# A change to a kernel

A Trainium2 kernel in raw Bass. Each change is traced through the code before it is run; then its result is given, and at the end why.

## The inputs

From the reference program:

~~~python
kernel_name = 'mk_vit_tower_d1_tok_img1024_r4_061dac'
~~~

The reference program's inputs, by name, type and shape:

~~~text
x: float32 [32, 3, 96, 96]
L0_tok_W: float32 [256, 768]
L0_tok_b: float32 [256]
L0_tok_cls_token: float32 [1, 1, 256]
L0_tok_pos_enc: float32 [1, 37, 256]
L0_attn_Wq: float32 [256, 256]
L0_attn_Wk: float32 [256, 256]
L0_attn_Wo: float32 [256, 256]
L0_attn_U_b: float32 [256, 64]
L0_attn_V_b: float32 [256, 64]
L0_attn_W_b: float32 [256, 64]
L0_attn_bias_b: float32 [256]
L0_attn_U_t: float32 [256, 64]
L0_attn_V_t: float32 [256, 64]
L0_attn_W_t: float32 [256, 64]
L0_attn_X_t: float32 [256, 64]
L0_attn_bias_t: float32 [256]
L0_attn_alpha: float32 []
L0_ffn_w_router: float32 [256, 8]
L0_ffn_b_router: float32 [8]
L0_ffn_w1: float32 [8, 256, 1024]
L0_ffn_b1: float32 [8, 1024]
L0_ffn_w2: float32 [8, 1024, 256]
L0_ffn_b2: float32 [8, 256]
~~~

## The kernel

This version passes the check below. Parts that the changes do not touch are left out, as marked.

~~~python
import concourse.bass as bass
from concourse import mybir
from contextlib import ExitStack
import numpy as np
B, CH, IMG, PATCH = 32, 3, 96, 16
NP_ = IMG // PATCH
T = NP_ * NP_ + 1
N = B * T
D = 256
KD = D // 128
R = 64
NE, F = 8, 1024
KF = F // 128
CAP = max(1, int(1.25 * N / NE))
SLOT_TILES = 2
PAIRS = KF // 2
SL = CAP + CAP % 2
ST = 96
SIZES = [min(ST, SL - s * ST) for s in range(SLOT_TILES)]
TT = 128
NT = -(-N // TT)
LAST = N - (NT - 1) * TT
KP = CH * PATCH * PATCH // 128
GROUPS = [(0, 3), (3, 3), (6, 2), (8, 2)]
HELD = 1
BRIDGES = {('slots', 0): 2}
WARM_UP = 6
CHOICES = [(0, 6), (6, 4)]
ENDS = [0] + [-(-(t0 + n) * TT // T) for t0, n in GROUPS[:2]] + [B]
PATCHES = list(zip(ENDS[:-1], ENDS[1:]))
NP2 = T - 1
FIRST = PATCHES[0][1] * NP2
PIECES = [(0, 1), (1, 3), (3, KP)]
SPLIT = (1, 2)
PARTED = (0, 1)
INSIDE = KP // 2 - 1
GROUP = max(n for _, n in GROUPS) * TT
EVEN = max(GROUPS[g][1] for g in PARTED) * TT
WIDE = max(PATCHES[g][1] - PATCHES[g][0] for g in SPLIT) * NP2
EPS = 1e-5
VECS = T + 4
READ = NE + 1
FLOOR = -87.5
SC = NE * SLOT_TILES
PARTS = 3
ID_SUM = 2
ID_PARTS = ID_SUM + 1
EVEN_ROWS = 16
NOWHERE = 1000.0
def layout(*widths):
    ends = np.cumsum(widths)
    return [slice(int(e - w), int(e)) for w, e in zip(widths, ends)]
C_ID, C_SCALE, C_NEG, C_IOTA, C_IDS, C_TRASH, C_EPS = layout(128, T, TT, SL + 1, ID_SUM * NT, SC, 1)
A_WQ, A_WK, A_WO, A_V, A_W, A_U, A_X = layout(KD * D, KD * D, KD * D, *(4 * [KD * 2 * R]))
# ... lines 55 to 68 left out
def even_runs(rows):
    whole = rows // EVEN_ROWS * EVEN_ROWS
    return [(0, whole), (whole, rows)] if whole < rows else [(0, rows)]
def blocks(a):
    return a.reshape(-1, 128, a.shape[-1]).transpose(1, 0, 2).reshape(128, -1)
def vit_block(nc, first, patches, const, vectors, attn, w1, w2, b2_rows, xrows, out):
    f32r = mybir.dt.float32r
    f32, bf16, i32, u32 = mybir.dt.float32, mybir.dt.bfloat16, mybir.dt.int32, mybir.dt.uint32
    ALU, ACT, AX = mybir.AluOpType, mybir.ActivationFunctionType, mybir.AxisListType
    with ExitStack() as ctx:
        def sb(name, shape, dt=f32):
            return ctx.enter_context(nc.sbuf_tensor(name, shape, dt))
        def sem(name):
            return ctx.enter_context(nc.semaphore(name))
# ... lines 83 to 88 left out
        eps_col = cst[:, C_EPS]
        def wide(ap, k=KD):
            return ap.rearrange("p (k n) -> p k n", k=k)
        def grid(row, tiles, k, n, p=TT):
            return row.rearrange("p (a b n) -> p a b n", a=1, b=1).broadcast_to((p, tiles, k, n))
        def spread(per_choice, tiles, n, p=TT):
            return per_choice.rearrange("p t (k a) -> p t k a", a=1).broadcast_to((p, tiles, 2, n))
# ... lines 96 to 101 left out
        att = sb("att", [128, A_X.stop])
# ... lines 103 to 106 left out
        patch_t = sb("patch_t", [128, KP * (B * NP2 - FIRST)])
        split = [sb(f"split{i}", [128, max(KF * D, KP * width)], f32r) for i, width in enumerate((D, D, WIDE, WIDE))]
        tok_h, tok_l = (wide(t[:, 0:KP * D], KP) for t in split[:2])
        patch_h, patch_l = (wide(t[:, 0:KP * WIDE], KP) for t in split[2:])
        w2_h, w2_l = ([wide(split[i][:, 0:KF * D], KF) for i in pair] for pair in ((0, 2), (1, 3)))
        h_t = sb("h_t", [128, KD, N])
        h2_t = sb("h2_t", [128, KD, N])
        xn_t = [sb(f"xn_t{q}", [128, KD, GROUP]) for q in range(2)]
# ... lines 115 to 119 left out
        h2 = sb("h2", [TT, NT, D])
        onehot = sb("onehot", [TT, NT, SL])
        rows_in = [sb(f"rows_in{q}", [ST, SLOT_TILES, D]) for q in range(2)]
        def held(i, k):
            return first_t[:, :, :].rearrange("p k d -> p (k d)")[:, i * SL:(i + k) * SL].rearrange("p (k s) -> p k s", k=k)
        hid, buf_t = held(0, KF), [held(KF, KD), held(KF + KD, KD)]
        hid_hl = sb("hid_hl", [128, KF, 2, SL], f32r)
        flat_parts = hid_hl[:, :, :, :].rearrange("p f a s -> p (f a s)")
        xn_parts = {0: [wide(flat_parts[:, i * KD * EVEN:(i + 1) * KD * EVEN]) for i in range(2)],
                    1: [wide(t[:, :, :].rearrange("p k n -> p (k n)")[:, 0:KD * EVEN]) for t in (patch_h, patch_l)]}
        out_t, out_low = held(KF + 2 * KD, KD), held(KF + 3 * KD, KD)
        out_s = [sb(f"out_s{q}", [ST, SLOT_TILES, D]) for q in range(2)]
        w1_s = [wide(w, KD) for w in (sb("w1_even", [128, KD * F])[:, :], patch_t[:, 0:KD * F])]
        w2_s = [wide(w, KF) for w in (sb("w2_even", [128, KF * D])[:, :], patch_t[:, KD * F:KD * F + KF * D])]
        m_a = sb("m_a", [128, KD, 2 * R])
        m_c = sb("m_c", [128, KD, 2 * R])
        m_h, m_l = (sb(n, [128, 3, KD, 2 * R], f32r) for n in ("m_h", "m_l"))
        uw = sb("uw", [128, D])
        u_scale = sb("u_scale", [128, 1])
        bias_s = sb("bias_s", [128, KD])
        bias_o = sb("bias_o", [128, KD])
        table = sb("table", [128, KD, T])
        wr_c = sb("wr_c", [128, KD, READ])
        read_s = sb("read_s", [TT, NT, READ])
        squares = sb("squares", [TT, NT])
        mean_mat = sb("mean_mat", [128, 128])
# ... lines 146 to 186 left out
        ps = ctx.enter_context(nc.psum_tensor("ps", [128, 8 * 512], f32))
        def bank(b):
            return ps[:, b * 512:(b + 1) * 512]
        MARKS_BANK = 6
        DOWN_BANKS = (4, 7)
# ... lines 192 to 199 left out
        patch_used = sem("patch_used")
        psum_filled = sem("psum_filled")
        dve_drained = sem("dve_drained")
        act_drained = sem("act_drained")
        dve_step = sem("dve_step")
        var_ready, std_ready = sem("var_ready"), sem("std_ready")
        means_read, squared = sem("means_read"), sem("squared")
        stats1_ready, stats2_ready = sem("stats1_ready"), sem("stats2_ready")
        rows_stored = [sem(f"rows_stored{g}") for g in range(len(GROUPS))]
        out_stored = sem("out_stored")
        added = sem("added")
        out_free = sem("out_free")
        below_ready, exp_ready = sem("below_ready"), sem("exp_ready")
        coef_ready = sem("coef_ready")
        chosen_ready = sem("chosen_ready")
        w1_in = [sem(f"w1_in{q}") for q in range(2)]
        w2_in = [sem(f"w2_in{q}") for q in range(2)]
        onehot_ready, picked = sem("onehot_ready"), sem("picked")
        places_known, rows_marked = sem("places_known"), sem("rows_marked")
        marks_ready, marks_looked, src_ready, dst_ready = (
            sem(n) for n in ("marks_ready", "marks_looked", "src_ready", "dst_ready"))
        gathered = [sem(f"gathered{q}") for q in range(2)]
        in_turned, buf_ready, half_ready = sem("in_turned"), sem("buf_ready"), sem("half_ready")
        up_done, hid_ready, down_done, out_t_ready = (
            sem(n) for n in ("up_done", "hid_ready", "down_done", "out_t_ready"))
        out_turned, out_s_ready = sem("out_turned"), sem("out_s_ready")
        logits_read, biases_ready = sem("logits_read"), sem("biases_ready")
        slots_known = sem("slots_known")
        w2_high, w2_split = sem("w2_high"), sem("w2_split")
        hid_high, hid_split, low_read = sem("hid_high"), sem("hid_split"), sem("low_read")
        prepared = sem("prepared")
        last_b2_in = sem("last_b2_in")
        A, B_, C, E = range(len(GROUPS))
        UNITS = [("proj", A, 0), ("mac", 0, 2), ("uw", 0, 1), ("norm1", A, 0), ("proj", B_, 3), ("norm1", B_, 3),
                 ("xn_t", A, 1), ("proj", C, 2), ("a", A, 0), ("norm1", C, 1), ("xn_t", B_, 3), ("zc", A, 2),
                 ("zc", B_, 3), ("xn_t", C, 1), ("a", B_, 2), ("norm1", E, 1), ("zc", C, 3), ("y", A, 0), ("y", B_, 2),
                 ("xn_t", E, 1), ("norm2", A, 0), ("zc", E, 1), ("a", E, 3), ("norm2", B_, 2), ("a", C, 1), ("y", E, 3),
                 ("y", C, 1), ("norm2", E, 3), ("norm2", C, 1), ("slots", 0, 0), ("pick", 0, 2), ("slots", 1, 0),
                 ("pick", 1, 2)]
        PLACE = {(kind, n): u for u, (kind, n) in enumerate(unit[:2] for unit in UNITS if unit[0] != "pick")}
        PICK_SLOT = 2
        DVE_ORDER = [("proj", A), ("uw", 0), ("proj", B_), ("stats1", B_), ("xn_low", A), ("rstd1", B_), ("proj", C),
# ... lines 242 to 245 left out
        ACT_ORDER = [("mac", 0), ("root1", A), ("norm1", A), ("xn_high", A), ("m_high", 0), ("root1", B_), ("norm1", B_),
# ... lines 247 to 250 left out
        POOL_ORDER = (A, B_, C)
        EARLY = [("stats1", A), ("rstd1", A)]
        LAST_READ = {"proj": "proj", "uw": "uw", "zc": "sums", "a": "prod", "y": "add_up", "slots": "count",
                     "mac": "mac", "norm1": "norm1"}
        def last_read(kind, n):
            if kind == "xn_t":
                return ("xn_low", n) if n in PARTED else ("xn_copy", n)
            if kind == "norm2":
                return max(("rows2", n), ("keep2", n), key=ACT_ORDER.index)
            return LAST_READ[kind], n
        READS = [last_read(kind, n) for kind, n, _ in UNITS if kind != "pick"]
        READS += [step for step in ACT_ORDER if step[0] in ("rows2", "keep2") and step not in READS]
        DVE_READS = [step for step in DVE_ORDER if step in READS]
        ACT_READS = [step for step in ACT_ORDER if step in READS]
        def drained(eng, kind, n):
            done(eng, last_read(kind, n))
        def done(eng, step):
            if step in DVE_READS:
                eng.wait_ge(dve_drained, DVE_READS.index(step) + 1)
            else:
                eng.wait_ge(act_drained, ACT_READS.index(step) + 1)
        def nth(order, kinds, step):
            return [s for s in (EARLY if order is DVE_ORDER else []) + order if s[0] in kinds].index(step) + 1
        def slot(kind, n):
            s = next(unit[2] for unit in UNITS if unit[:2] == (kind, n))
            return ps[:, s * 1024:(s + 1) * 1024]
        def slots_at(n):
            return slot("slots", n)[0:TT, 0:CHOICES[n][1] * NE]
        pick_slot = wide(ps[:, PICK_SLOT * 1024:(PICK_SLOT + 1) * 1024])[:, :, 0:SL]
        def filled(eng, kind, n):
            eng.wait_ge(psum_filled, PLACE[kind, n] + 1)
            return slots_at(n) if kind == "slots" else slot(kind, n)
        def rows_of(t):
            return TT if t < NT - 1 else LAST
        def patch_cols(g):
            a, b = PATCHES[g]
            return KP * (a * NP2 - FIRST), KP * (b * NP2 - FIRST)
        def tile_parts(a, b):
            return [(TT, a, b)] if b < NT else [(TT, a, NT - 1), (LAST, NT - 1, NT)]
        def group_cols(g):
            t0, n = GROUPS[g]
            return t0 * TT, min(N, (t0 + n) * TT)
        def group_width(g):
            c0, c1 = group_cols(g)
            return c1 - c0
        def patch_width(g):
            return (PATCHES[g][1] - PATCHES[g][0]) * NP2
        def raw_patches(g):
            return wide(patch_t[:, slice(*patch_cols(g))], KP)
        block = ctx.enter_context(nc.Block())
        @block.sync
        def _(sp):
            for i, (a, b) in enumerate(PIECES):
                w = D + FIRST
                sp.dma_start(first_t[:, a:b].rearrange("p k d -> p (k d)"), first[:, a * w:b * w]).then_inc(first_in[i], 16)
            sp.dma_start(vecs[:, :], vectors).then_inc(vec_in, 16)
            sp.dma_start(att[:, :], attn).then_inc(attn_in, 16)
            for g in range(1, len(PATCHES)):
                c0, c1 = patch_cols(g)
                sp.dma_start(patch_t[:, c0:c1], patches[:, c0:c1]).then_inc(patch_in[g], 16)
                if g == 1:
                    sp.dma_start(cst[:, :], const).then_inc(const_in, 16)
            def load_w1(e, q):
                sp.dma_start(w1_s[q], w1[e].rearrange("(k p) f -> p k f", p=128)).then_inc(w1_in[q], 16)
            def load_w2(e, q):
                sp.dma_start(w2_s[q], w2[e].rearrange("(k p) d -> p k d", p=128)).then_inc(w2_in[q], 16)
            for e in range(2):
                if e == 1:
                    sp.wait_ge(psum_filled, PLACE["proj", len(PATCHES) - 1] + 1)
                load_w1(e, e)
                load_w2(e, e)
            sp.wait_ge(pool_set, 2)
            for s, size in enumerate(SIZES):
                sp.dma_start(out[N + s * ST:N + s * ST + size], zeros[0:size, :]).then_inc(out_stored, 16)
            def store_rows(dram, rows, t0, n, stored):
                whole = n - (t0 + n == NT)
                for a, b in even_runs(TT):
                    sp.dma_start(dram[t0 * TT:(t0 + whole) * TT].rearrange("(t p) d -> p t d", p=TT)[a:b],
                                 rows[a:b, t0:t0 + whole]).then_inc(stored, 16)
                if whole < n:
                    for a, b in even_runs(LAST):
                        sp.dma_start(dram[N - LAST + a:N - LAST + b], rows[a:b, NT - 1]).then_inc(stored, 16)
            for step in ACT_ORDER:
                if step[0] == "rows2":
                    done(sp, step)
                    store_rows(xrows, xn, *GROUPS[step[1]], rows_stored[step[1]])
                elif step[0] == "keep2":
                    done(sp, step)
                    store_rows(out, h2, *GROUPS[step[1]], out_stored)
            sp.wait_ge(gathered[1], 16 * SLOT_TILES)
            for n in range(len(GROUPS)):
                drained(sp, "a", n)
            sp.dma_start(last_b2, b2_rows).then_inc(last_b2_in, 16)
            with sp.Fori(0, NE // 2 - 1) as i:
                for q in range(2):
                    e = 2 * i + q + 2
                    sp.wait_ge(up_done, (e - 1) * PAIRS)
                    load_w1(e, q)
                    sp.wait_ge(down_done, (e - 1) * KD)
                    load_w2(e, q)
            sp.wait_ge(added, NE * 16 * SLOT_TILES)
        @block.gpsimd
        def _(pool):
            pool.memset(mean_mat[:, :], 1.0 / D).then_inc(pool_set, 1)
            pool.memset(zeros[:, :], 0.0).then_inc(pool_set, 1)
            pool.memset(u_scale[:, :], 1.0).then_inc(pool_set, 1)
            pool.memset(ones[:, :], 1.0).then_inc(pool_set, 1)
            pool.memset(logit[:, NT - 1:NT], 0.0).then_inc(pool_set, 1)
            def by_image(ap):
                return ap.rearrange("p (b t) -> p b t", t=T)
            images = by_image(same_image[:, :])
            pool.memset(images[:, :, 0:1], 0.0).then_inc(pool_set, 1)
# ... lines 363 to 383 left out
            def gather(e, q):
                if e > SLOT_TILES:
                    pool.wait_ge(in_turned, e - 2)
                for s in range(SLOT_TILES):
                    c = e * SLOT_TILES + s
                    pool.indirect_dma_start(
                        out=rows_in[q][0:SIZES[s], s, :], out_offset=None, in_=xrows[:, :],
                        in_offset=bass.IndirectOffsetOnAxis(ap=src_row[0:SIZES[s], c:c + 1], axis=0),
                    ).then_inc(gathered[q], 16)
            def add_out(e, q):
                if e == 0:
                    pool.wait_ge(out_stored, 16 * (len(SIZES) + len(GROUPS) * len(even_runs(TT)) + len(even_runs(LAST))))
                else:
                    pool.wait_ge(added, e * 16 * SLOT_TILES)
                pool.sem_inc(out_free, 1)
                for s in range(SLOT_TILES):
# ... lines 400 to 406 left out
            for g, (t0, n) in enumerate(GROUPS):
                pool.wait_ge(rows_stored[g], 16 * (len(even_runs(TT)) + (t0 + n == NT) * len(even_runs(LAST))))
            pool.memset(spare[:, :], 0.0)
            pool.wait_ge(src_ready, 1)
# ... lines 411 to 419 left out
        def _(act):
            def copy(dst, src):
                return act.activation(dst, src, ACT.Copy)
            def take_roots(kind, g):
                base, parts = (0 if kind == "root1" else NT), tile_parts(GROUPS[g][0], sum(GROUPS[g]))
                if kind == "root1":
                    act.wait_ge(var_ready, nth(DVE_ORDER, ("stats1",), ("stats1", g)))
                    for r, a, b in parts:
                        ins = act.activation(std[0:r, a:b], mv[0:r, a:b, 1], ACT.Sqrt, bias=eps_col[0:r])
                else:
                    act.wait_ge(squared, nth(ACT_ORDER, ("squares2",), ("squares2", g)))
                    for r, a, b in parts:
                        ins = act.activation(std[0:r, base + a:base + b], squares[0:r, a:b], ACT.Sqrt,
                                             bias=eps_col[0:r], scale=1.0 / D)
                ins.then_inc(std_ready, 1)
            def means2(g):
                t0, n = GROUPS[g]
                p = filled(act, "norm2", g)
                for r, a, b in tile_parts(t0, t0 + n):
                    raw = p[0:r, 3 * D + (a - t0) * READ:3 * D + (b - t0) * READ]
                    ins = copy(read_s[0:r, a:b], raw.rearrange("p (t e) -> p t e", e=READ))
                ins.then_inc(means_read, 1)
            def sum_squares(g):
                act.wait_ge(means_read, nth(ACT_ORDER, ("means2",), ("means2", g)))
                drained(act, "xn_t", g)
                p = slot("norm2", g)
                t0, n = GROUPS[g]
                for i in range(n):
                    t = t0 + i
                    r = rows_of(t)
                    ins = act.activation(xn[0:r, t], p[0:r, i * D:(i + 1) * D], ACT.Square, bias=read_s[0:r, t, NE:],
                                         scale=-1.0, accum_out=squares[0:r, t:t + 1])
                ins.then_inc(squared, 1)
            def normalise(p, g, base):
                t0, n = GROUPS[g]
                for i in range(n):
                    t = t0 + i
                    r = rows_of(t)
                    ins = act.activation(xn[0:r, t], p[0:r, i * D:(i + 1) * D], ACT.Identity,
                                         bias=nmr[0:r, base + t:base + t + 1], scale=rstd[0:r, base + t:base + t + 1])
                return ins
            def rows2(g):
                act.wait_ge(stats2_ready, nth(DVE_ORDER, ("rstd2",), ("rstd2", g)))
                normalise(slot("norm2", g), g, NT).then_inc(act_drained, 1)
            def keep2(g):
                p = slot("norm2", g)
                t0, n = GROUPS[g]
                whole = n - (t0 + n == NT)
                ins = copy(h2[:, t0:t0 + whole], p[0:TT, 0:whole * D].rearrange("p (t d) -> p t d", t=whole))
                if whole < n:
                    ins = copy(h2[0:LAST, NT - 1], p[0:LAST, whole * D:n * D])
                ins.then_inc(act_drained, 1)
# ... lines 472 to 476 left out
            def patches_high(g, inside=None):
                act.wait_ge(patch_in[g], 16)
                for k in range(KP):
                    if g != SPLIT[0] and k < KP - 1:
                        act.wait_ge(patch_used, (SPLIT.index(g) - 1) * (KP - 1) + k + 1)
                    elif g != SPLIT[0]:
                        act.wait_ge(psum_filled, PLACE["proj", g - 1] + 1)
                    copy(patch_h[:, k, 0:patch_width(g)], raw_patches(g)[:, k]).then_inc(patch_high, 1)
                    if k == inside:
                        act.wait_ge(const_in, 16)
                        take_roots("root1", A)
# ... lines 488 to 526 left out
            copy(buf_t[0][:, 1:], pick_slot[:, 1:]).then_inc(half_ready, 1)
            act.wait_ge(places_known, 1)
            act.activation(row_marks, at_q, ACT.Copy, scale=ids[:, 0:1]).then_inc(rows_marked, 1)
            def hidden(e, q, pair):
                if pair == 0:
                    act.wait_ge(biases_ready, e + 1)
                act.wait_ge(up_done, e * PAIRS + pair + 1)
                for f in (2 * pair, 2 * pair + 1):
                    ins = act.activation(hid[:, f, :], bank(pair)[:, (f % 2) * SL:(f % 2 + 1) * SL], ACT.Gelu,
                                         bias=b1_cur[q][:, f:f + 1])
                ins.then_inc(hid_ready, 1)
            def split_w2_high(e, q):
                act.wait_ge(w2_in[q], 8 * (e - q) + 16)
                for pair in range(PAIRS):
                    f = slice(2 * pair, 2 * pair + 2)
                    copy(w2_h[q][:, f], w2_s[q][:, f]).then_inc(w2_high, 1)
            def read_low(e):
                for k in range(KD):
                    act.wait_ge(down_done, e * KD + k + 1)
                    copy(out_low[:, k], bank(DOWN_BANKS[k])[:, SL:2 * SL]).then_inc(low_read, 1)
            def weigh(e, q):
                act.wait_ge(out_turned, e + 1)
                act.wait_ge(coef_ready, e + 1)
                act.wait_ge(out_free, e + 1)
                for s, size in enumerate(SIZES):
                    ins = act.activation(out_s[q][0:size, s, :], bank(6)[0:size, s * D:(s + 1) * D], ACT.Copy,
                                         scale=coef_cur[q][0:size, s:s + 1])
                ins.then_inc(out_s_ready, 1)
            for pair in range(PAIRS):
                hidden(0, 0, pair)
            split_w2_high(1, 1)
            with act.Fori(0, NE // 2 - 1) as i:
                for j in range(2):
                    e = 2 * i + 1 + j
# ... lines 561 to 571 left out
        def _(dve):
            steps = [0]
            def step(ins):
                steps[0] += 1
                ins.then_inc(dve_step, 1)
                dve.wait_ge(dve_step, steps[0])
            def stats1(g):
                t0, n = GROUPS[g]
                p = filled(dve, "norm1", g)
                for i in range(n):
                    r = rows_of(t0 + i)
                    ins = dve.bn_stats(bn[0:r, t0 + i], p[0:r, i * D:(i + 1) * D])
                step(ins)
                for i in range(n):
                    ins = dve.bn_aggr(mv[0:rows_of(t0 + i), t0 + i], bn[0:rows_of(t0 + i), t0 + i])
                ins.then_inc(var_ready, 1)
            def spread_rows(kind, g):
                base = 0 if kind == "rstd1" else NT
                dve.wait_ge(std_ready, nth(ACT_ORDER, ("root1", "root2"), ("root1" if kind == "rstd1" else "root2", g)))
                parts = tile_parts(GROUPS[g][0], sum(GROUPS[g]))
                for r, a, b in parts:
# ... lines 593 to 599 left out
                for r, a, b in parts:
                    mean = mv[0:r, a:b, 0] if kind == "rstd1" else read_s[0:r, a:b, NE]
                    ins = dve.scalar_tensor_tensor(nmr[0:r, base + a:base + b], mean, -1.0,
                                                   rstd[0:r, base + a:base + b], ALU.mult, ALU.mult)
                ins.then_inc(stats1_ready if kind == "rstd1" else stats2_ready, 1)
            dve.wait_ge(vec_in, 16)
            dve.wait_ge(pool_set, 7)
# ... lines 607 to 617 left out
            def patches_low(g, stats_behind=None, rest_behind=None):
                for k in range(KP):
                    dve.wait_ge(patch_high, SPLIT.index(g) * KP + k + 1)
                    w = patch_width(g)
                    dve.tensor_tensor(patch_l[:, k, 0:w], raw_patches(g)[:, k], patch_h[:, k, 0:w], ALU.subtract
                                      ).then_inc(patch_split, 1)
                    if k == stats_behind:
                        stats1(A)
                    if k == rest_behind:
                        spread_rows("rstd1", A)
            def set_prefix():
                dve.wait_ge(const_in, 16)
                dve.tensor_copy(neg_prefix[:, :], cst[0:TT, C_NEG]).then_inc(prepared, 1)
            def per_token(c, n):
                return c.rearrange("p (t a) -> p t a", a=1).broadcast_to((TT, NT, n))
            def choose(g):
# ... lines 634 to 636 left out
                top1 = top2[:, ts, 0:1].broadcast_to((TT, n, NE))
                dve.wait_ge(stats2_ready, max(nth(DVE_ORDER, ("rstd2",), ("rstd2", m)) for m, (first, _) in enumerate(GROUPS)
                                              if first in tiles))
                for t in tiles:
# ... lines 641 to 650 left out
            def add_up(n):
                c0, c1 = group_cols(n)
                p = filled(dve, "y", n)
                for k in range(KD):
                    ins = dve.scalar_tensor_tensor(h2_t[:, k, c0:c1], p[:, k * 512:k * 512 + c1 - c0], bias_o[:, k:k + 1],
                                                   h_t[:, k, c0:c1], ALU.add, ALU.add)
                ins.then_inc(dve_drained, 1)
            def slots_of(g):
                return slots_at(g).rearrange("p (t e) -> p t e", e=NE)
            def place(g):
                t0, n = CHOICES[g]
                ts = slice(t0, t0 + n)
                filled(dve, "slots", g)
                step(dve.scalar_tensor_tensor(place0[:, ts], slots_of(g)[:, :, 0], 1.0, chosen[:, ts, 0], ALU.add, ALU.mult))
                for t in range(t0, t0 + n):
                    dve.tensor_scalar(onehot[:, t], iota_slot[:, 1:SL + 1], place0[:, t:t + 1], None, ALU.is_equal
                                      ).then_inc(onehot_ready, 1)
            def count(g):
                t0, n = CHOICES[g]
                ts = slice(t0, t0 + n)
                dve.tensor_tensor(by_expert[:, ts], is_one[:, ts],
                                  slots_of(g).rearrange("p t (a e) -> p t a e", a=1).broadcast_to((TT, n, 2, NE)),
                                  ALU.mult).then_inc(dve_drained, 1)
            def know():
                drained(dve, "slots", len(CHOICES) - 1)
                dve.tensor_reduce(slot_of[:, :], by_expert[:, :], AX.X, ALU.add).then_inc(slots_known, 1)
# ... lines 677 to 689 left out
            def multiply(n):
                c0, c1 = group_cols(n)
                if n == E:
                    dve.wait_ge(z_summed, nth(DVE_ORDER, ("sums",), ("sums", n)))
                    dve.wait_ge(pool_step, 1)
                    step(dve.tensor_tensor(z_s[R:, c0:c1], z_run[R:, c0:c1], z_s[R:, c0:c1], ALU.mult))
                    drained(dve, "zc", n)
                    step(dve.tensor_tensor(prod[:, c0:c1], c_run[:, c0:c1], z_s[:, c0:c1], ALU.mult))
                else:
                    dve.wait_ge(scaled, POOL_ORDER.index(n) + 1)
                p = filled(dve, "a", n)
                dve.tensor_tensor(prod[:, c0:c1], p[:, 0:c1 - c0], prod[:, c0:c1], ALU.mult).then_inc(dve_drained, 1)
# ... lines 702 to 748 left out
            def marked(ins):
                steps[0] += 1
                ins.then_inc(dve_step, 1)
                return steps[0]
            def behind(n):
                dve.wait_ge(dve_step, n)
            def find_slots(a, b):
                if b == NT:
                    dve.wait_ge(pool_set, 10)
                for r, i, j in tile_parts(a, b):
                    if i < j:
                        dve.tensor_tensor(at_p[0:r, i:j], grid(iota_slot[0:r, 0:ST], j - i, 2, ST, r),
                                          spread(slot_p[0:r, i:j], j - i, ST, r), ALU.is_equal)
            def part_of(c):
                return marked(dve.tensor_copy(parts[:, :, :, c], weight[:, :, :]))
            def rest_after(c):
                return marked(dve.tensor_tensor(weight[:, :, :], weight[:, :, :], parts[:, :, :, c], ALU.subtract))
# ... lines 766 to 779 left out
            def take_in(e, q, first=False):
                if first:
                    dve.wait_ge(picked, 1)
                    src = pick_slot
                else:
                    dve.wait_ge(in_turned, e)
                    src = wide(bank(5)[:, 0:KD * SL])
                half = slice(0, 1 if first else KD)
                dve.tensor_copy(buf_t[q][:, half], src[:, half]).then_inc(buf_ready, 1)
                if not first:
                    load_biases(e, q)
            def load_biases(e, q):
                dve.tensor_copy(b1_cur[q][:, :], b1_t[:, bass.ds(e * KF, KF)])
                dve.tensor_copy(b2_cur[q][:, :], b2_t[:, bass.ds(e * KD, KD)]).then_inc(biases_ready, 1)
            def split_hidden(e):
                for pair in range(PAIRS):
                    f = slice(2 * pair, 2 * pair + 2)
                    dve.wait_ge(hid_ready, e * PAIRS + pair + 1)
                    dve.tensor_copy(hid_hl[:, f, 0], hid[:, f]).then_inc(hid_high, 1)
                    dve.wait_ge(hid_high, (e - 1) * PAIRS + pair + 1)
                    dve.tensor_tensor(hid_hl[:, f, 1], hid[:, f], hid_hl[:, f, 0], ALU.subtract).then_inc(hid_split, 1)
            def split_w2_low(e, q, pairs):
                for pair in pairs:
                    f = slice(2 * pair, 2 * pair + 2)
                    dve.wait_ge(w2_high, (e - 1) * PAIRS + pair + 1)
                    dve.tensor_tensor(w2_l[q][:, f], w2_s[q][:, f], w2_h[q][:, f], ALU.subtract).then_inc(w2_split, 1)
            def read_both(e, q):
                for k in range(KD):
                    dve.wait_ge(low_read, (e - 1) * KD + k + 1)
                    ins = dve.scalar_tensor_tensor(out_t[:, k, :], bank(DOWN_BANKS[k])[:, 0:SL], b2_cur[q][:, k:k + 1],
                                                   out_low[:, k], ALU.add, ALU.add)
                ins.then_inc(out_t_ready, 1)
            def read_out(e, q):
                for k in range(KD):
                    dve.wait_ge(down_done, e * KD + k + 1)
                    ins = dve.tensor_scalar(out_t[:, k, :], bank(DOWN_BANKS[k])[:, 0:SL], b2_cur[q][:, k:k + 1],
                                            None, ALU.add)
                ins.then_inc(out_t_ready, 1)
# ... lines 818 to 872 left out
            for e in range(2):
                dve.tensor_copy(coef_cur[e][:, :], coef[:, e * SLOT_TILES:(e + 1) * SLOT_TILES]).then_inc(coef_ready, 1)
            read_out(0, 0)
            split_w2_low(1, 1, range(PAIRS))
# ... lines 877 to 887 left out
            def last_coef(s, size):
                c = (NE - 1) * SLOT_TILES + s
                return coef[0:size, c:c + 1]
# ... lines 891 to 896 left out
            for s, size in enumerate(SIZES):
                dve.wait_ge(down_done, (NE - 1) * KD + s + 1)
                dve.scalar_tensor_tensor(out_s[1][0:size, s, :], bank(DOWN_BANKS[s])[0:size, 0:D], last_coef(s, size),
                                         last_bias[0:size, s], ALU.mult, ALU.add).then_inc(out_s_ready, 1)
        @block.tensor
        def _(pe):
            def look_up(dst):
                pe.wait_ge(marks_ready, 1)
                pe.wait_ge(rows_marked, 1)
                pe.wait_ge(pool_set, 10)
                for t in range(NT):
                    for k in range(2):
                        ins = pe.matmul(dst, at_p[:, t, k, :], marks[:, t, k].rearrange("p c q -> p (c q)"),
                                        start=t + k == 0, stop=t == NT - 1 and k == 1)
                ins.then_inc(marks_looked, 1)
            def pick(g):
                t0, c = CHOICES[g]
                if g == 0:
                    pick_tiles(range(t0, t0 + c - HELD), range(KD))
                    return
                pick_tiles(range(t0 - HELD, t0), range(KD))
                for k in range(KD):
                    pick_tiles(range(t0, t0 + c), [k]).then_inc(picked, 1)
            def pick_tiles(tiles, halves):
                for t in tiles:
                    for m, (first, _n) in enumerate(GROUPS):
                        if t == first:
                            done(pe, ("rows2", m))
                    pe.wait_ge(onehot_ready, t + 1)
                    for k in halves:
                        ins = pe.matmul(pick_slot[:, k, :], xn[:, t, k * 128:(k + 1) * 128], onehot[:, t, :],
                                        start=t == 0, stop=t == NT - 1)
                return ins
            def factor_product(dst, n, m, factor):
                products = [(factor, xn_t[n % 2])]
                if n in PARTED:
                    high, low = xn_parts[n]
                    products = [(m_h[:, m], high), (m_l[:, m], high), (m_h[:, m], low)]
                width = EVEN if n in PARTED else group_width(n)
                for i, (w, x) in enumerate(products):
                    for k in range(KD):
                        ins = pe.matmul(dst[:, 0:width], w[:, k, :], x[:, k, 0:width],
                                        start=i + k == 0, stop=i == len(products) - 1 and k == KD - 1)
                return ins
            def claim(u):
                before = [v for v in range(u) if UNITS[v][2] == UNITS[u][2]]
                if before and UNITS[u][:2] != ("pick", len(CHOICES) - 1):
                    drained(pe, *UNITS[before[-1]][:2])
# ... lines 945 to 947 left out
            def bridge(products, spare):
                for _ in range(products):
                    pe.matmul(spare, mean_mat[:, :], mean_mat[:, :], start=True, stop=True)
# ... lines 951 to 971 left out
            def turned_back(n):
                p = slot("xn_t", n)
                drained(pe, "norm1", n)
                t0, c = GROUPS[n]
                if n == E:
                    pe.wait_ge(pool_set, 9)
                for i in range(c):
                    for k in range(KD):
                        ins = pe.transpose(p[:, k * 512 + i * TT:k * 512 + (i + 1) * TT],
                                           xn[:, t0 + i, k * 128:(k + 1) * 128], ident)
                return ins
            for u, (kind, n, _slot) in enumerate(UNITS):
# ... lines 984 to 1009 left out
                elif kind == "proj":
                    nb = PATCHES[n][1] - PATCHES[n][0]
                    if n in SPLIT:
                        pe.wait_ge(tok_split, len(PIECES))
                        products = [(tok_h, patch_h), (tok_l, patch_h), (tok_h, patch_l)]
                        for k in range(KP):
# ... lines 1016 to 1022 left out
                            if (n, k) == (B_, INSIDE):
                                claim(PLACE["norm1", A])
                                rows_turned("norm1", A).then_inc(psum_filled, 1)
                            if (n, k) == (C, INSIDE):
                                claim(PLACE["norm1", B_])
                                rows_turned("norm1", B_).then_inc(psum_filled, 1)
                                claim(PLACE["xn_t", A])
                                turned_back(A).then_inc(psum_filled, 1)
                    else:
                        for i, (a, b) in enumerate(PIECES):
# ... lines 1033 to 1071 left out
                elif kind == "pick":
                    pick(n)
                    continue
                ins.then_inc(psum_filled, 1)
            def turn_in(e, q):
                pe.wait_ge(gathered[q], 16 * (e + q))
                for k in range(KD):
                    for s, size in enumerate(SIZES):
                        ins = pe.transpose(bank(5)[:, k * SL + s * ST:k * SL + s * ST + size],
                                           rows_in[q][0:size, s, k * 128:(k + 1) * 128], ident[0:size, 0:size])
                ins.then_inc(in_turned, 1)
            def up(e, q, pair, reused):
                if pair == 0:
                    pe.wait_ge(w1_in[q], 8 * (e - q) + 16)
                    pe.wait_ge(buf_ready, e + 1)
                if reused:
                    pe.wait_ge(hid_ready, (e - 1) * PAIRS + pair + 1)
                for f in (2 * pair, 2 * pair + 1):
                    for k in range(KD):
                        ins = pe.matmul(bank(pair)[:, (f % 2) * SL:(f % 2 + 1) * SL], w1_s[q][:, k, f * 128:(f + 1) * 128],
                                        buf_t[q][:, k, :], start=k == 0, stop=k == KD - 1)
                ins.then_inc(up_done, 1)
            def up_first():
                pe.wait_ge(w1_in[0], 16)
                for k, f in ((0, 0), (0, 2), (1, 0), (1, 2), (0, 1), (1, 1), (0, 3), (1, 3)):
                    if (k, f) == (0, 0):
                        pe.wait_ge(buf_ready, 1)
                    if (k, f) == (1, 0):
                        pe.wait_ge(half_ready, 1)
                    ins = pe.matmul(bank(f // 2)[:, (f % 2) * SL:(f % 2 + 1) * SL], w1_s[0][:, k, f * 128:(f + 1) * 128],
                                    buf_t[0][:, k, :], start=k == 0, stop=k == KD - 1)
                    if k == KD - 1 and f % 2:
                        ins.then_inc(up_done, 1)
            def down(e, q, d, blocks):
                for f in blocks:
                    if d == 0 and f % 2 == 0:
                        pe.wait_ge(hid_ready, e * PAIRS + f // 2 + 1)
                    ins = pe.matmul(bank(DOWN_BANKS[d])[:, 0:SL], w2_s[q][:, f, d * 128:(d + 1) * 128], hid[:, f, :],
                                    start=f == 0, stop=f == KF - 1)
                if blocks[-1] == KF - 1:
                    ins.then_inc(down_done, 1)
            def down_split(e, q, d, blocks):
                dst = bank(DOWN_BANKS[d])
                if blocks[0] == 0:
                    pe.wait_ge(out_t_ready, e)
                for f in blocks:
                    if d == 0 and f % 2 == 0:
                        pe.wait_ge(hid_split, (e - 1) * PAIRS + f // 2 + 1)
                    cols = slice(d * 128, (d + 1) * 128)
                    pe.matmul(dst[:, 0:2 * SL], w2_h[q][:, f, cols], hid_hl[:, f].rearrange("p a s -> p (a s)"),
                              start=f == 0, stop=False)
                    ins = pe.matmul(dst[:, 0:SL], w2_l[q][:, f, cols], hid_hl[:, f, 0], start=False, stop=f == KF - 1)
                if blocks[-1] == KF - 1:
                    ins.then_inc(down_done, 1)
            def turn_out(e):
                pe.wait_ge(out_t_ready, e + 1)
                for s, size in enumerate(SIZES):
                    for k in range(KD):
                        ins = pe.transpose(bank(6)[0:size, s * D + k * 128:s * D + (k + 1) * 128],
                                           out_t[:, k, s * ST:s * ST + size], ident)
                ins.then_inc(out_turned, 1)
            def down_rows(e, q, s):
                dst = bank(DOWN_BANKS[s])[0:SIZES[s], 0:D]
                if s == 0:
                    pe.wait_ge(out_t_ready, e)
                for f in range(KF):
                    high, low = (hid_hl[:, f, i, s * ST:s * ST + SIZES[s]] for i in range(2))
                    if s == 0 and f % 2 == 0:
                        pe.wait_ge(hid_high, (e - 1) * PAIRS + f // 2 + 1)
                    pe.matmul(dst, high, w2_h[q][:, f, :], start=f == 0, stop=False)
                    pe.matmul(dst, high, w2_l[q][:, f, :], start=False, stop=False)
                    if s == 0 and f % 2 == 0:
                        pe.wait_ge(hid_split, (e - 1) * PAIRS + f // 2 + 1)
                    ins = pe.matmul(dst, low, w2_h[q][:, f, :], start=False, stop=f == KF - 1)
                ins.then_inc(down_done, 1)
            def expert(e, q, first=False, last=False):
                if first:
                    up_first()
                else:
                    up(e, q, 0, True)
                    turn_out(e - 1)
                for pair in range(2 if first else 1, PAIRS - 1):
                    up(e, q, pair, not first)
                up(e, q, PAIRS - 1, not first)
                if first:
                    look_up(bank(MARKS_BANK)[0:ST, 0:(ID_PARTS + PARTS) * SC])
                    pe.wait_ge(w2_in[q], 8 * (e - q) + 16)
                    down(e, q, 0, range(KF))
                    down(e, q, 1, range(KF - 2))
                    turn_in(e + 1, 1 - q)
                    down(e, q, 1, range(KF - 2, KF))
                    return
                pe.wait_ge(w2_split, e * PAIRS)
                if last:
                    for s in range(SLOT_TILES):
                        down_rows(e, q, s)
                    return
                down_split(e, q, 0, range(KF - 2))
                turn_in(e + 1, 1 - q)
                down_split(e, q, 0, range(KF - 2, KF))
                down_split(e, q, 1, range(KF))
            for n in (C, E):
                drained(pe, "norm2", n)
            drained(pe, "slots", len(CHOICES) - 1)
            expert(0, 0, first=True)
            with pe.Fori(0, NE // 2 - 1) as i:
                for j in range(2):
                    expert(2 * i + 1 + j, 1 - j)
            expert(NE - 1, 1, last=True)
def kernel(x, L0_tok_W, L0_tok_b, L0_tok_cls_token, L0_tok_pos_enc, L0_attn_Wq, L0_attn_Wk, L0_attn_Wo,
# ... lines 1182 to 1186 left out
    def rows(*parts):
        return np.concatenate([np.asarray(p).reshape(-1, D) for p in parts])
    def wide(*parts):
        return np.concatenate([np.asarray(p) for p in parts], 1)
    feats = np.asarray(x).reshape(B, CH, NP_, PATCH, NP_, PATCH).transpose(1, 3, 5, 0, 2, 4).reshape(KP * 128, B, NP2)
# ... lines 1192 to 1208 left out
    args = [nc.dram_tensor(name, a.shape, f32, kind="ExternalInput").ap() for name, a in arrays.items()]
    args.append(nc.dram_tensor("xrows", (N, D), f32).ap())
    args.append(nc.dram_tensor("out_rows", (N + SL, D), f32, kind="ExternalOutput").ap())
# ... lines 1212 to 1215 left out
~~~

## The check

Each version is built for the chip and then run in the instruction-level simulator with its race detector on. The run must end, and the outputs must be finite and agree with the reference within bounds. A version can fail by a data race, a semaphore race, a deadlock, NaN or inf, wrong values, a read of memory that it has not written, or a refusal by the build. The simulator fills memory that was never written with NaN and refuses most reads of bytes that still belong to an earlier tile.

## Change 1, to the kernel above

~~~diff
--- before.py
+++ after.py
@@ -129,8 +129,11 @@
                     1: [wide(t[:, :, :].rearrange("p k n -> p (k n)")[:, 0:KD * EVEN]) for t in (patch_h, patch_l)]}
         out_t, out_low = held(KF + 2 * KD, KD), held(KF + 3 * KD, KD)
         out_s = [sb(f"out_s{q}", [ST, SLOT_TILES, D]) for q in range(2)]
-        w1_s = [wide(w, KD) for w in (sb("w1_even", [128, KD * F])[:, :], patch_t[:, 0:KD * F])]
-        w2_s = [wide(w, KF) for w in (sb("w2_even", [128, KF * D])[:, :], patch_t[:, KD * F:KD * F + KF * D])]
+        w1_first = wide(sb("w1_even", [128, KD * F])[:, :], KD)
+        w2_first = wide(sb("w2_even", [128, KF * D])[:, :], KF)
+        w1_s = [wide(w, KD) for w in (att[:, 0:KD * F], patch_t[:, 0:KD * F])]
+        w2_s = [wide(w, KF) for w in (h_t[:, :, :].rearrange("p k n -> p (k n)")[:, 0:KF * D],
+                                      patch_t[:, KD * F:KD * F + KF * D])]
         m_a = sb("m_a", [128, KD, 2 * R])
         m_c = sb("m_c", [128, KD, 2 * R])
         m_h, m_l = (sb(n, [128, 3, KD, 2 * R], f32r) for n in ("m_h", "m_l"))
@@ -214,6 +217,7 @@
         chosen_ready = sem("chosen_ready")
         w1_in = [sem(f"w1_in{q}") for q in range(2)]
         w2_in = [sem(f"w2_in{q}") for q in range(2)]
+        first_w1_in, first_w2_in = sem("first_w1_in"), sem("first_w2_in")
         onehot_ready, picked = sem("onehot_ready"), sem("picked")
         places_known, rows_marked = sem("places_known"), sem("rows_marked")
         marks_ready, marks_looked, src_ready, dst_ready = (
@@ -310,15 +314,15 @@
                 sp.dma_start(patch_t[:, c0:c1], patches[:, c0:c1]).then_inc(patch_in[g], 16)
                 if g == 1:
                     sp.dma_start(cst[:, :], const).then_inc(const_in, 16)
-            def load_w1(e, q):
-                sp.dma_start(w1_s[q], w1[e].rearrange("(k p) f -> p k f", p=128)).then_inc(w1_in[q], 16)
-            def load_w2(e, q):
-                sp.dma_start(w2_s[q], w2[e].rearrange("(k p) d -> p k d", p=128)).then_inc(w2_in[q], 16)
-            for e in range(2):
-                if e == 1:
-                    sp.wait_ge(psum_filled, PLACE["proj", len(PATCHES) - 1] + 1)
-                load_w1(e, e)
-                load_w2(e, e)
+            def load_w1(e, into, landed):
+                sp.dma_start(into, w1[e].rearrange("(k p) f -> p k f", p=128)).then_inc(landed, 16)
+            def load_w2(e, into, landed):
+                sp.dma_start(into, w2[e].rearrange("(k p) d -> p k d", p=128)).then_inc(landed, 16)
+            load_w1(0, w1_first, first_w1_in)
+            load_w2(0, w2_first, first_w2_in)
+            sp.wait_ge(psum_filled, PLACE["proj", len(PATCHES) - 1] + 1)
+            load_w1(1, w1_s[1], w1_in[1])
+            load_w2(1, w2_s[1], w2_in[1])
             sp.wait_ge(pool_set, 2)
             for s, size in enumerate(SIZES):
                 sp.dma_start(out[N + s * ST:N + s * ST + size], zeros[0:size, :]).then_inc(out_stored, 16)
@@ -330,6 +334,9 @@
                 if whole < n:
                     for a, b in even_runs(LAST):
                         sp.dma_start(dram[N - LAST + a:N - LAST + b], rows[a:b, NT - 1]).then_inc(stored, 16)
+            drained(sp, "uw", 0)
+            drained(sp, "mac", 0)
+            load_w1(2, w1_s[0], w1_in[0])
             for step in ACT_ORDER:
                 if step[0] == "rows2":
                     done(sp, step)
@@ -337,17 +344,21 @@
                 elif step[0] == "keep2":
                     done(sp, step)
                     store_rows(out, h2, *GROUPS[step[1]], out_stored)
-            sp.wait_ge(gathered[1], 16 * SLOT_TILES)
+            for n in range(len(GROUPS)):
+                drained(sp, "y", n)
+            load_w2(2, w2_s[0], w2_in[0])
+            def load_behind(e, q):
+                sp.wait_ge(up_done, (e - 1) * PAIRS)
+                load_w1(e, w1_s[q], w1_in[q])
+                sp.wait_ge(down_done, (e - 1) * KD)
+                load_w2(e, w2_s[q], w2_in[q])
+            load_behind(3, 1)
             for n in range(len(GROUPS)):
                 drained(sp, "a", n)
             sp.dma_start(last_b2, b2_rows).then_inc(last_b2_in, 16)
-            with sp.Fori(0, NE // 2 - 1) as i:
+            with sp.Fori(0, NE // 2 - 2) as i:
                 for q in range(2):
-                    e = 2 * i + q + 2
-                    sp.wait_ge(up_done, (e - 1) * PAIRS)
-                    load_w1(e, q)
-                    sp.wait_ge(down_done, (e - 1) * KD)
-                    load_w2(e, q)
+                    load_behind(2 * i + q + 4, q)
             sp.wait_ge(added, NE * 16 * SLOT_TILES)
         @block.gpsimd
         def _(pool):
@@ -536,7 +547,7 @@
                                          bias=b1_cur[q][:, f:f + 1])
                 ins.then_inc(hid_ready, 1)
             def split_w2_high(e, q):
-                act.wait_ge(w2_in[q], 8 * (e - q) + 16)
+                act.wait_ge(w2_in[q], 8 * (e + q))
                 for pair in range(PAIRS):
                     f = slice(2 * pair, 2 * pair + 2)
                     copy(w2_h[q][:, f], w2_s[q][:, f]).then_inc(w2_high, 1)
@@ -1082,23 +1093,24 @@
                 ins.then_inc(in_turned, 1)
             def up(e, q, pair, reused):
                 if pair == 0:
-                    pe.wait_ge(w1_in[q], 8 * (e - q) + 16)
+                    pe.wait_ge(w1_in[q], 8 * (e + q))
                     pe.wait_ge(buf_ready, e + 1)
+                weights = w1_s[q] if reused else w1_first
                 if reused:
                     pe.wait_ge(hid_ready, (e - 1) * PAIRS + pair + 1)
                 for f in (2 * pair, 2 * pair + 1):
                     for k in range(KD):
-                        ins = pe.matmul(bank(pair)[:, (f % 2) * SL:(f % 2 + 1) * SL], w1_s[q][:, k, f * 128:(f + 1) * 128],
+                        ins = pe.matmul(bank(pair)[:, (f % 2) * SL:(f % 2 + 1) * SL], weights[:, k, f * 128:(f + 1) * 128],
                                         buf_t[q][:, k, :], start=k == 0, stop=k == KD - 1)
                 ins.then_inc(up_done, 1)
             def up_first():
-                pe.wait_ge(w1_in[0], 16)
+                pe.wait_ge(first_w1_in, 16)
                 for k, f in ((0, 0), (0, 2), (1, 0), (1, 2), (0, 1), (1, 1), (0, 3), (1, 3)):
                     if (k, f) == (0, 0):
                         pe.wait_ge(buf_ready, 1)
                     if (k, f) == (1, 0):
                         pe.wait_ge(half_ready, 1)
-                    ins = pe.matmul(bank(f // 2)[:, (f % 2) * SL:(f % 2 + 1) * SL], w1_s[0][:, k, f * 128:(f + 1) * 128],
+                    ins = pe.matmul(bank(f // 2)[:, (f % 2) * SL:(f % 2 + 1) * SL], w1_first[:, k, f * 128:(f + 1) * 128],
                                     buf_t[0][:, k, :], start=k == 0, stop=k == KD - 1)
                     if k == KD - 1 and f % 2:
                         ins.then_inc(up_done, 1)
@@ -1106,7 +1118,7 @@
                 for f in blocks:
                     if d == 0 and f % 2 == 0:
                         pe.wait_ge(hid_ready, e * PAIRS + f // 2 + 1)
-                    ins = pe.matmul(bank(DOWN_BANKS[d])[:, 0:SL], w2_s[q][:, f, d * 128:(d + 1) * 128], hid[:, f, :],
+                    ins = pe.matmul(bank(DOWN_BANKS[d])[:, 0:SL], w2_first[:, f, d * 128:(d + 1) * 128], hid[:, f, :],
                                     start=f == 0, stop=f == KF - 1)
                 if blocks[-1] == KF - 1:
                     ins.then_inc(down_done, 1)
@@ -1155,7 +1167,7 @@
                 up(e, q, PAIRS - 1, not first)
                 if first:
                     look_up(bank(MARKS_BANK)[0:ST, 0:(ID_PARTS + PARTS) * SC])
-                    pe.wait_ge(w2_in[q], 8 * (e - q) + 16)
+                    pe.wait_ge(first_w2_in, 16)
                     down(e, q, 0, range(KF))
                     down(e, q, 1, range(KF - 2))
                     turn_in(e + 1, 1 - q)
~~~

### Trace

1. Hunks in order.
 - Allocation: `w1_even` and `w2_even` keep their tiles under the names `w1_first` and `w2_first`. `w1_s[0]` becomes `att[:, 0:KD * F]`. `w2_s[0]` becomes the first `KF * D` columns of flattened `h_t`.
 - Semaphores: `first_w1_in` and `first_w2_in` are added.
 - SP loads: the loaders take a target and a semaphore. Expert 0 goes to the first tiles, expert 1 to the `patch_t` views.
 - SP: `load_w1(2, ...)` is placed behind `drained` of "uw" and "mac", before the row stores.
 - SP: the `gathered[1]` wait goes. `load_w2(2, ...)` sits behind `drained(sp, "y", n)`, then `load_behind(3, 1)`, then `last_b2`, then a loop of `NE // 2 - 2` trips.
 - ACT `split_w2_high`: the threshold becomes `8 * (e + q)`.
 - PE `up`, `up_first`, `down`, `expert`: the same threshold, `weights`, and the first tiles for expert 0.

2. Shapes. `KD * D` = 512 and `KD * 2 * R` = 256, so `att` is 3*512 + 4*256 = 2560 columns. `KD * F` = 2048 fits and ends exactly where `A_U` begins: `A_WQ`, `A_WK`, `A_WO` fill 0:1536, `A_V` 1536:1792, `A_W` 1792:2048. `h_t` has 2*1184 = 2368 columns and `KF * D` = 2048 fits. Both are plain f32 SBUF views with partitions in dim 0, so they are legal as DMA targets and matmul operands. No tile is added, so SBUF use is unchanged.

3. Semaphore values for w1 and w2. Side 0 loads experts 2, 4, 6, so `w1_in[0]` reaches 16, 32, 48. The waits `8 * (e + 0)` give 16, 32, 48. Side 1 loads 1, 3, 5, 7, reaching 16, 32, 48, 64, and `8 * (e + 1)` gives the same four numbers. `w2_in` counts alike. The old side-1 formula, 8*(e-1)+16, equals 8*(e+1), so only side 0 shifts.

4. Can two loads in flight on one of these semaphores satisfy a wait early? The Trainium skill warns that two DMAs sharing a semaphore can fill a count with partial completions. Expert 4's w1 load waits `up_done >= 3 * 4 = 12`, so expert 2's products are complete and its 16 had arrived. Its w2 load waits `down_done >= 6`, behind expert 2's split and products. Expert 3 waits 8 and 4, expert 7 waits 24 and 12. Each side has one load in flight per semaphore.

5. SP loop trips. `NE // 2 - 2` = 2. Trip 0 issues experts 4 and 5, trip 1 issues 6 and 7. With 0 and 1 first, then 2, then 3, each expert is loaded once.

6. Expert 0 under the new names. `up_first` waits `first_w1_in` 16 and reads `w1_first`. It covers f = 0 to 3, thus pairs 0 and 1. Pairs 2 and 3 go through `up(0, 0, pair, False)`, where `weights` is `w1_first` and `pair == 0` is false, so no `w1_in` wait is needed. `down` is called only in the `first` branch, behind `pe.wait_ge(first_w2_in, 16)`. Experts 1 to 6 pass `not first` = True and take `w1_s[q]`; expert 7 does as well.

7. Is `att` still read when expert 2's w1 lands? SP waits `drained(sp, "uw", 0)` and `drained(sp, "mac", 0)`, which resolve to the DVE step ("uw", 0) and the ACT step ("mac", 0). Both are reads of finished PSUM results, so the PE products that filled those slots have completed. Query, key and output weights with two of the 256-wide blocks lie in the overwritten range. The lines with the `mac` and `uw` operands, and the factors given to `factor_product`, are left out. A raw factor read from `A_V` or `A_W` in a later "zc" unit would collide. The cut exactly at `A_U` leaves the last two blocks intact and agrees with two products for `m_a` and `m_c` plus a raw third factor further up. The printed lines show no later read of 0:2048. This stays a residual doubt.

8. Is `h_t` still read when expert 2's w2 lands? The printed reader is `add_up`, which takes `h_t[:, k, c0:c1]` and increments `dve_drained` on its last instruction. SP waits for "y" of all four groups. VectorE is strict FIFO, so the k = 0 read precedes the counted k = 1. PE transposes for the "norm1" units come before "y" of E in `UNITS`; E's y is at a later place than every norm1, and `add_up` waits for it with `filled(dve, "y", n)`. So PE reads are ordered before the load through DVE. Later normalisation uses `h2_t`. An alias of `h_t` in the left-out declarations cannot be seen.

9. The removed `sp.wait_ge(gathered[1], 16 * SLOT_TILES)`. What did it hold? It stood before the `last_b2` load. Now `load_behind(3, 1)` precedes that load and needs `up_done >= 8`. Expert 1's `up` waits `buf_ready` 2, which follows `in_turned` 1 in `take_in`, which follows `turn_in(1, 1)` with `gathered[1]` at 16*(1+1) = 32. The old condition is implied, and the `drained(sp, "a", n)` waits remain.

10. Does the later `last_b2` load make a cycle? SP now reaches it after `down_done >= 4`. Its DVE consumer feeds `last_bias`. That value is first read in the tail after the loop, and `last_coef` is defined just before the left-out lines in front of it. A wait for `last_b2_in` before expert 1 finished would deadlock, but the printed structure points to the tail. SP then waits for nothing that needs `last_b2_in` until expert 7, whose loads need only `up_done` 24 and `down_done` 12.

11. Does an early SP wait hold up a store that PE needs? "uw" and "mac" are in the first units and depend only on inputs already issued, attention weights among them. The zero-row stores are issued before. The row stores follow and feed `rows_stored`; the "y" waits come after them and do not depend on gathers. No cycle forms.

12. `w1_s[1]` and `w2_s[1]` in `patch_t`. Their load still waits `psum_filled` for the last "proj". Expert 3 overwrites w2 after `down_done` 4; expert 1's products waited `w2_split` 4, and the low split reads `w2_s` only behind `w2_high`. All ACT and DVE reads are therefore before the load.

13. ACT at expert 2: `split_w2_high(2, 0)` waits `w2_in[0]` 16 and reads the new `h_t` view; `w2_h[0]` itself is unchanged. The DVE split follows through `w2_high`, so it sees the landed weights too.

14. Weighing. Counts, trips, names and removed waits all close. The riskiest new access is expert 2's w1 load into `att`, closed by `drained(sp, "uw", 0)` and `drained(sp, "mac", 0)` as far as printed; a hidden late reader of `A_V` or `A_W` would make it a race. Next is the `h_t` load, closed by the "y" waits. The forecast is a pass.

Verdict before the run: it passes the check (chance of passing: 81 in 100).

### Result

The version passed the check. It also gave the right result on a Trainium2 chip.

## Why change 1 passed

A near version failed with a data race:

~~~text
RaceCondition: Single-core race (core 0)
READ(att) without proper synchronization with prior op WRITE(att) that updates w1_in0 to 16, but this READ only waited on w1_in0 >= 0. The prior op is SDMA packets on HWDGE queue of SP (qSPDynamicHW) engines 0,1,2,3,4,5,6,7,8,9,10,11,12,13,14,15 (#14 on engine 0).
Prior Instruction I-70 :  SP DMACopy wait:S[act_drained]>=1 out=[dt.float32@att_set:[[2560, 128], [1024, 2], [1, 1024]]] in=[dt.float32@w1_set+524288:[[1024, 128], [131072, 2], [1, 1024]]] queue=qSPDynamicHW mode=Copy oob_is_err=True cce_op=AluOpType.bypass single_packet=False ant_dge_precooked=True  update:S[w1_in0]+=16
[cut]
~~~

From that version to this one:

~~~diff
--- before.py
+++ after.py
@@ -548,5 +548,5 @@
                 ins.then_inc(hid_ready, 1)
             def split_w2_high(e, q):
-                act.wait_ge(w2_in[q], 8 * (e - 2 + q) + 16)
+                act.wait_ge(w2_in[q], 8 * (e + q))
                 for pair in range(PAIRS):
                     f = slice(2 * pair, 2 * pair + 2)
@@ -1094,11 +1094,12 @@
             def up(e, q, pair, reused):
                 if pair == 0:
-                    pe.wait_ge(w1_in[q], 8 * (e - 2 + q) + 16)
+                    pe.wait_ge(w1_in[q], 8 * (e + q))
                     pe.wait_ge(buf_ready, e + 1)
+                weights = w1_s[q] if reused else w1_first
                 if reused:
                     pe.wait_ge(hid_ready, (e - 1) * PAIRS + pair + 1)
                 for f in (2 * pair, 2 * pair + 1):
                     for k in range(KD):
-                        ins = pe.matmul(bank(pair)[:, (f % 2) * SL:(f % 2 + 1) * SL], w1_s[q][:, k, f * 128:(f + 1) * 128],
+                        ins = pe.matmul(bank(pair)[:, (f % 2) * SL:(f % 2 + 1) * SL], weights[:, k, f * 128:(f + 1) * 128],
                                         buf_t[q][:, k, :], start=k == 0, stop=k == KD - 1)
                 ins.then_inc(up_done, 1)
~~~

Expert 0's weights moved to `w1_first`, and `w1_s[0]` became columns of `att`, which receive expert 2's weights early. The easiest break is expert 0's up product. `up_first` does only pairs 0 and 1; pairs 2 and 3 go through `up(0, 0, pair, False)`. There neither the `pair == 0` wait nor the `reused` wait runs. The line that holds is `weights = w1_s[q] if reused else w1_first`; `pe.wait_ge(first_w1_in, 16)` in `up_first` already covers that tile.

The near version has `w1_s[q]` in that matmul. Its message names the write: SP's load into `att` from offset 524288, which is 2 * 262144, so expert 2, with `w1_in0` going to 16. The read "only waited on w1_in0 >= 0", as pairs 2 and 3 have no wait on that semaphore. The part of the message shown does not name the reader's instruction. The threshold edit is inert: 8 * (e - 2 + q) + 16 equals 8 * (e + q). The operand is therefore the only difference that counts, and it changes only where `reused` is False, so the reader is one of those matmuls.

The original kernel used `w1_s[0]` there safely, because it held expert 0's own weights and `up_first` had waited `w1_in[0]` 16.

The rule comes from the message: a read of bytes that a prior DMA wrote needs proper synchronization with that write, such as a wait for that DMA's increment. The Trainium skill's DMA page agrees that only the full 16 means the data has landed.

The trace in hindsight. The forecast was right. Step 6 decided it: it follows pairs 2 and 3 into `up(0, 0, pair, False)` and shows that `weights` is `w1_first`, the line the near version lacks. Step 14 ranks the `att` load riskiest, and the near race is indeed against that load. Step 7 rested on left-out operand lines and guessed that columns 0:2048 had no later reader; step 10 guessed where the consumer of `last_b2_in` stands; step 8 could not see an alias of `h_t`. The run finds no race or hang at these places in the simulator, and the chip run gave the right result.

To carry over. When the first trip's weights move to their own buffer and the old name is reused for a later load, check every call that the first trip makes through shared helpers, including calls whose guarded waits are skipped.
